# A change to a kernel

A Trainium2 kernel in raw Bass. Each change is traced through the code before it is run; then its result is given, and at the end why.

## The inputs

From the reference program:

~~~python
kernel_name = 'mk_prb_d2_jaxref_r4_139f95'
~~~

The reference program's inputs, by name, type and shape:

~~~text
L0_attn_x: float32 [4, 1024, 256]
L0_attn_W_qkv: float32 [256, 768]
L0_attn_b_qkv: float32 [768]
L0_attn_W_out: float32 [256, 256]
L0_attn_b_out: float32 [256]
L0_ffn_Wq: float32 [256, 256]
L0_ffn_routers: float32 [255, 256]
L0_ffn_leaf_keys: float32 [256, 256]
L0_ffn_leaf_values: float32 [256, 256]
L0_ffn_Wout_w: float32 [256, 256]
L0_ffn_Wout_b: float32 [256]
L1_attn_W_kqv: float32 [256, 768]
L1_attn_b_kqv: float32 [768]
L1_attn_W_o: float32 [256, 256]
L1_attn_b_o: float32 [256]
L1_ffn_router_w: float32 [256, 8]
L1_ffn_gate_w: float32 [8, 256, 256]
L1_ffn_up_w: float32 [8, 256, 256]
L1_ffn_down_w: float32 [8, 256, 256]
L1_ffn_shared_gate_w: float32 [256, 512]
L1_ffn_shared_up_w: float32 [256, 512]
L1_ffn_shared_down_w: float32 [512, 256]
~~~

## The kernel

This version passes the check below. Parts that the changes do not touch are left out, as marked.

~~~python
from contextlib import ExitStack
import concourse.bass as bass
from concourse import mybir
F32 = mybir.dt.float32
BF16 = mybir.dt.bfloat16
F32R = mybir.dt.float32r
ACT = mybir.ActivationFunctionType
ALU = mybir.AluOpType
AX = mybir.AxisListType
P = 128
B, T, D = 4, 1024, 256
N = B * T
NT = N // P
TB = T // P
KD = D // P
H, DK = 16, 16
NODE = 255
DEPTH = 8
E, ES = 8, 2
EA = E + ES
FF = 256
C = 512
NC_ = T // C
EPS = 1e-5
SCALE = 1.0 / DK ** 0.5
# ... lines 26 to 28 left out
G4 = 4
NG = H // G4
PAIRS = [(0, 0), (0, 1), (1, 0), (1, 1), (0, 2), (2, 0)]
ROWS = len(PAIRS) * DK
ROWS_M = ROWS + 3
class Steps:
# ... lines 35 to 40 left out
    def enter(self, i, per):
        self.outer.append((self.at, self.n))
        self.at, self.n = self.at + self.n + i * per, 0
    def leave(self, count, per):
        assert self.n == per, (self.n, per)
        self.at, self.n = self.outer.pop()
        self.n += count * per
def spread(main, other):
    merged, k = [], 0
    for i, item in enumerate(main):
        merged.append(item)
        upto = len(other) * (i + 1) // len(main)
        merged += other[k:upto]
        k = upto
    return merged
steps = [(qc, kt) for qc in range(NC_) for kt in range(4 * (qc + 1))]
units = [(hh, i, part) for hh in range(G4) for i in range(TB) for part in range(1 + (i >= 4))]
NS_, NU = len(steps), len(units)
AT = NU // 8
# ... lines 60 to 67 stand in the diff
        for t in range(NS_):
            found = []
            if g + 1 < NG:
                found = [("A", g + 1, u) for u in range(AT * t, min(NU, AT * t + AT))]
                if AT * t < NU <= AT * t + AT:
                    found.append(("N", g + 1, 0))
            more = t + 1 < NS_
            order += found[0:2] + [("S0", g, t + 1)] * more + found[2:3] + [("S1", g, t + 1)] * more
            order += found[3:4] + [("PV", g, t)] + found[4:]
# ... lines 77 to 88 stand in the diff
        back, more = j > 0, j + 1 < TB
        for e in ("K0", "H0", "K0L", "H1", "K1", "H2", "T0", "K1A", "H3", "T1", "H4", "H5", "T1L", "T2",
                  "H6", "H7", "T3", "H8", "H9", "H10"):
            if e[0] == "H":
                order.append((e, j))
            elif e[0] == "K" and back:
                order.append((e, j - 1))
            elif e[0] == "T" and more:
                order.append((e, j + 1))
    return order + [(e, TB - 1) for e in ("K0", "K0L", "K1", "K1A")]
def expert_order():
    order = []
    for q in range(NQ + 2):
        for e, lag in (("G", 0), ("X", 1), ("U", 0), ("D", 2), ("M", 0)):
            if 0 <= q - lag < NQ:
                order.append((e, q - lag))
    return order
ATTENTION, TILES, EXPERTS = attention_order(), tile_order(), expert_order()
BOTH = spread(EXPERTS, TILES)
USES = [e for e in TILES if e[0] in ("T1", "T2", "T3", "K0", "K1")]
TILE_USE = {e: n for n, e in enumerate(USES)}
# ... lines 110 to 115 stand in the diff
def build(nc, x, w_qkv, b_qkv, w_out, b_out0, wq, routersT, leafT, woutT, wout_b, w_kqv, b_kqv, b_kq, w_o,
          b_o, router_w, w_gate, w_up, w_down, out):
    ctx = ExitStack()
    with ctx:
        def sb(name, shape, dt=F32):
            return ctx.enter_context(nc.sbuf_tensor(name, shape, dt))
        xs = sb("xs", [P, NT, D])
        wqkv_r = sb("wqkv_r", [P, 2, KD, 3 * D], F32R)
        rq_r = sb("rq_r", [P, 2, KD, D], F32R)
        wout_r = sb("wout_r", [P, 2, KD, D], F32R)
        lw_r = sb("lw_r", [P, 2, KD, D], F32R)
        wkqv_r = sb("wkqv_r", [P, 2, KD, 3 * D], F32R)
        wo_r = sb("wo_r", [P, 2, KD, D], F32R)
        rw_r = sb("rw_r", [P, 2, KD, E], F32R)
        rw_s = sb("rw_s", [P, KD, E])
# ... lines 131 to 134 left out
        ident = sb("ident", [P, P])
# ... lines 136 to 146 left out
        xbT = sb("xbT", [P, 2, KD, T], F32R)
        nmp = sb("nmp", [P, G4, TB, 2])
        nm = sb("nm", [P, TB, G4])
        nmr = sb("nmr", [P, TB, G4])
        nmb = sb("nmb", [P, TB, G4], BF16)
        ns = sb("ns", [P, TB, 3, G4])
        rc = sb("rc", [P, G4, G4])
        LG = sb("LG", [P, TB, E])
        LP = sb("LP", [P, TB, E])
        CMB = sb("CMB", [P, TB, E])
# ... lines 157 to 164 left out
        free, pieces = [0], []
        def take(shape, dt=F32, rows=P):
            words = 1
            for n in shape:
                words *= n
            if dt == BF16:
                words //= 2
            pieces.append(nc.alloc_sbuf_tensor_at(f"piece{len(pieces)}", [rows, *shape], dt, offset=base + 4 * free[0]))
            free[0] += (words + 7) // 8 * 8
            assert free[0] <= AREA, free[0]
            return pieces[-1][(slice(None),) * (1 + len(shape))]
# ... lines 176 to 181 stand in the diff
        ctxN = take([TB, D])
        CA = take([C])
        NR = take([T], BF16, rows=3 * G4)
        cT8 = take([T], rows=E)
# ... lines 186 to 192 stand in the diff
        cb = [take([T]) for _ in range(2)]
        SG = [take([C]) for _ in range(2)]
        HS = [take([C]) for _ in range(2)]
        HF = [take([C]) for _ in range(2)]
        h_at = free[0]
        HR = [take([2, C], F32R) for _ in range(4)]
        tiles_at = free[0]
        free[0] = h_at
        YT = take([KD, NC_, C])
        free[0] = tiles_at
        prod = take([H, H, DK])
        qkv = [take([H, 3, DK]) for _ in range(2)]
        gates = [take([D]) for _ in range(2)]
        xn = [take([D]) for _ in range(2)]
        xnT = [take([2, KD, P], F32R) for _ in range(2)]
# ... lines 208 to 211 left out
        ctx0 = [take([H, DK]) for _ in range(2)]
        tree = [take([2 ** l]) for l in range(1, DEPTH)]
        leaf = [take([D // 2, 2]) for _ in range(2)]
        clT = [take([2, 4, P], F32R) for _ in range(2)]
        free[0] = 0
        wq_s, rT_s, lT_s, wwT_s = (take([KD, D]) for _ in range(4))
        wqkv_s, wkqv_s = (take([KD, 3 * D]) for _ in range(2))
        wout_s, wo_s = (take([KD, D]) for _ in range(2))
        eraw = [take([KD, 3 * FF]) for _ in range(2)]
        ehl = [take([2, KD, 3 * FF], F32R) for _ in range(2)]
        assert free[0] <= tiles_at
        free[0] = tiles_at
# ... lines 224 to 226 left out
        PS = ctx.enter_context(nc.psum_tensor("PS", [P, 8, C], F32))
        ACC, TILE = 3, 7
        scr_parts = nc.dram_tensor("scr_parts", (4, P, 3, T), BF16).ap()
        scr_ones = nc.dram_tensor("scr_ones", (3 * G4, T), BF16).ap()
        scr_cmb = nc.dram_tensor("scr_cmb", (EA, T), F32).ap()
        scr_w = nc.dram_tensor("scr_w", (EA, P, 2, KD, 3 * FF), F32).ap()
        s = {name: ctx.enter_context(nc.semaphore(name)) for name in (
            "folds_loaded x_loaded others_loaded w_loaded const_done fold_done high_done low_done brow_loaded "
            "bsum_ready blow_ready bias_ready ones_stored consts_ready eraw0 eraw1 ehigh_done elow_done e_stored0 e_stored1 "
            "d_step p_step "
            "var_ready rstd_ready xn_ready xT_done xhigh_ready xlow_ready half_ready proj1_done "
            "proj2_done qkv_ready tanh_done gate_ready mulp_done part_reduced shifted probs_ready "
# ... lines 239 to 250 stand in the diff
        def W(eng, name, b, per, c):
            if c > 0:
                eng.wait_ge(s[name] if isinstance(name, str) else name, b * per + c)
        block = ctx.enter_context(nc.Block())
        @block.sync
        def _(sp):
            xv = x.rearrange("(n p) d -> p n d", p=P)
            wv = lambda w: w.rearrange("(k p) n -> p k n", p=P)
            row = lambda a: a.rearrange("(o n) -> o n", o=1)
            sp.dma_start(xs[:, 0:TB, :], xv[:, 0:TB, :]).then_inc(s["x_loaded"], 16)
            for dst, src in ((wq_s, wq), (rT_s, routersT), (lT_s, leafT), (wwT_s, woutT)):
                sp.dma_start(dst, wv(src)).then_inc(s["folds_loaded"], 16)
            for o, src in ((0, b_qkv), (3 * D, b_out0), (6 * D, wout_b), (5 * D, b_o)):
                sp.dma_start(braw[:, o:o + src.shape[0]], row(src)).then_inc(s["brow_loaded"], 16)
            sp.dma_start(braw[:, 4 * D:5 * D], row(b_kqv)[:, 2 * D:3 * D]).then_inc(s["brow_loaded"], 16)
            for dst, src in ((wqkv_s, w_qkv), (wout_s, w_out), (wkqv_s, w_kqv), (wo_s, w_o), (rw_s[:, :, :], router_w)):
                sp.dma_start(dst, wv(src)).then_inc(s["w_loaded"], 16)
            sp.dma_start(bkq[:, :], b_kq).then_inc(s["w_loaded"], 16)
            sp.wait_ge(s["consts_ready"], 1)
            sp.dma_start(scr_ones, NR).then_inc(s["ones_stored"], 16)
            for c in range(NC_):
                sp.dma_start(scr_cmb[E:EA, c * C:(c + 1) * C], plain_ones).then_inc(s["ones_stored"], 16)
            for e in range(EA + 1):
                if e < EA:
                    if e >= 2:
                        sp.wait_ge(s["elow_done"], e - 1)
                    for o, w in enumerate((w_gate, w_up, w_down)):
                        sp.dma_start(eraw[e % 2][:, :, o * FF:(o + 1) * FF], wv(w[e])).then_inc(eraw_loaded[e % 2], 16)
                if e == 1:
                    for i in range(1, B):
                        sp.dma_start(xs[:, i * TB:(i + 1) * TB, :], xv[:, i * TB:(i + 1) * TB, :]).then_inc(s["others_loaded"], 16)
                if e >= 1:
                    sp.wait_ge(s["elow_done"], e)
                    sp.dma_start(scr_w[e - 1], ehl[(e - 1) % 2].bitcast(F32)).then_inc(e_stored[(e - 1) % 2], 16)
            def attention(b):
                def store_parts(n):
                    W(sp, "parts_ready", b, 8, 4 * n + 4)
                    for blk in KQ_ORDER[2 * n:2 * n + 2]:
                        sp.dma_start(scr_parts[blk], parts[:, blk, :, :]).then_inc(s["parts_stored"], 16)
# ... lines 290 to 308 stand in the diff
                store_parts(1)
# ... lines 310 to 319 stand in the diff
                sp.dma_start(cb[slot], src).then_inc(ec[slot], 16)
            def experts(b):
                W(sp, "pv_done", b, NG * NS_, NG * NS_)
                W(sp, "cmb_stored", b, 16, 16)
                for e in range(2):
                    load_cb(e, e)
                for e in range(2, EA):
                    W(sp, "hf_ready", b, NQ, 4 * (e - 1))
                    load_cb(e, e % 2)
                W(sp, "y_added", b, TB, TB)
                ov = out.rearrange("(b n p) d -> b p n d", p=P, b=B)
                sp.dma_start(ov[bass.ds(b, 1), :, :, :].rearrange("o p n d -> p (o n) d"),
                             xs[:, bass.ds(b * TB, TB), :]).then_inc(s["stored"], 16)
            for slot in range(2):
                sp.wait_ge(e_stored[slot], 16 * (EA // 2))
            with sp.Fori(0, B - 1) as b:
# ... lines 336 to 339 left out
            sp.wait_ge(s["stored"], B * 16)
        @block.gpsimd
        def _(pool):
            G = nc.gpsimd
            step = Steps(pool, s["p_step"])
            step.did(G.memset(ident[:, :], 0.0))
            step.did(G.affine_select(out=ident[:, :], in_=ident[:, :], compare_op=ALU.not_equal, fill=1.0,
                                     base=0, pattern=[[-1, P]], channel_multiplier=1))
            G.memset(NR, 1.0)
# ... lines 349 to 358 left out
            G.tensor_scalar(identb[:, :], ident[:, :], 1.0, None, ALU.mult).then_inc(s["const_done"], 1)
# ... lines 360 to 363 left out
            def tile(kind, j, bt):
# ... lines 365 to 368 left out
                if h < len(SHARE):
# ... lines 370 to 373 left out
                    i = G.tensor_tensor(prod[:, a:z, :, :], q[:, a:z, :].unsqueeze(2).to_broadcast([P, z - a, H, DK]),
                                        k.unsqueeze(1).to_broadcast([P, z - a, H, DK]), ALU.mult)
# ... lines 376 to 378 left out
                for l in levels:
# ... lines 380 to 387 left out
                    to = leaf[sl] if l == DEPTH - 1 else tree[l].rearrange("p (n c) -> p n c", c=2)
                    step.did(G.tensor_tensor(to[:, :, 1], tree[l - 1], g[:, m - 1:2 * m - 1], ALU.mult))
                    i = G.tensor_tensor(to[:, :, 0], tree[l - 1], to[:, :, 1], ALU.subtract)
# ... lines 391 to 394 left out
                if 6 <= h < 6 + len(SHARE):
# ... lines 396 to 399 left out
                    i = G.tensor_tensor(prod[:, a:z, :, :], prob[:, a:z, :].unsqueeze(2).to_broadcast([P, z - a, DK, H]),
                                        v.rearrange("p g d -> p d g").unsqueeze(1).to_broadcast([P, z - a, DK, H]), ALU.mult)
                    if h - 6 == len(SHARE) - 1:
                        i.then_inc(s["mulp_done"], 1)
            def expert(kind, q, b):
                if kind != "M":
# ... lines 406 to 421 left out
            def both(b, events):
                for kind, n in events:
                    if kind[0] in "THK":
                        tile(kind, n, b + 1)
                    else:
                        expert(kind, n, b)
            def start(b):
# ... lines 429 to 435 stand in the diff
            pool.wait_ge(s["blow_ready"], 1)
            G.dma_start(bias_r[1:2, :], blow.bitcast(F32)).then_inc(s["bias_ready"], 16)
            power(1, 0)
            for kind, j in TILES:
                tile(kind, j, 0)
            per = TB * (1 + 2 * (DEPTH - 2) + 1)
            for slot in range(2):
# ... lines 443 to 454 left out
        def _(dve):
            V = nc.vector
            step = Steps(dve, s["d_step"])
            def low(to, whole, high):
                return V.tensor_tensor(to, whole, high.bitcast(F32), ALU.subtract)
            def norm_stats(tile0, sl, first=0):
                lo = sl * TB
                V.memset(pause[:, :], 0.0)
                for j in range(first, TB):
                    i = V.bn_stats(st[:, lo + j, :], xs[:, tile0 + j, :])
# ... lines 465 to 469 left out
                V.tensor_scalar(var[:, lo:lo + TB], mv[:, lo:lo + TB, 1], EPS, None, ALU.add).then_inc(s["var_ready"], 1)
# ... lines 471 to 475 left out
            V.tensor_tensor(braw[:, 3 * D:4 * D], braw[:, 3 * D:4 * D], braw[:, 6 * D:7 * D], ALU.add).then_inc(s["bsum_ready"], 1)
            dve.wait_ge(s["high_done"], 1)
            low(blow, braw[:, 0:6 * D], bias_r[0:1, :]).then_inc(s["blow_ready"], 1)
            for n, (r, w) in enumerate(((wqkv_r, wqkv_s), (wout_r, wout_s), (wkqv_r, wkqv_s), (wo_r, wo_s), (rw_r, rw_s[:, :, :]))):
                dve.wait_ge(s["high_done"], n + 2)
                low(r[:, 1, :, :], w, r[:, 0, :, :])
            dve.wait_ge(s["high_done"], 7)
            low(rq_r[:, 1, :, :], PS[:, 0:2, 0:D], rq_r[:, 0, :, :])
            low(lw_r[:, 1, :, :], PS[:, 2:4, 0:D], lw_r[:, 0, :, :]).then_inc(s["low_done"], 1)
            def tile(kind, j, bt):
                sl = j % 2
                q, k, v = (qkv[sl][:, :, i, :] for i in range(3))
                def scores(a, z):
                    return V.tensor_tensor(prod[:, a:z, :, :], q[:, a:z, :].unsqueeze(2).to_broadcast([P, z - a, H, DK]),
                                           k.unsqueeze(1).to_broadcast([P, z - a, H, DK]), ALU.mult)
                def values(a, z):
                    return V.tensor_tensor(prod[:, a:z, :, :], prob[:, a:z, :].unsqueeze(2).to_broadcast([P, z - a, DK, H]),
                                           v.rearrange("p g d -> p d g").unsqueeze(1).to_broadcast([P, z - a, DK, H]), ALU.mult)
                def summed(a, z):
                    return V.tensor_reduce(att[:, a:z, :], prod[:, a:z, :, :], AX.X, ALU.add)
                if kind == "T0":
                    W(dve, "xT_done", bt, TB, j - 1)
                    V.tensor_scalar(xn[sl], xs[:, bt * TB + j, :], mv[:, j, 0:1], rstd[:, j:j + 1],
                                    ALU.subtract, ALU.mult).then_inc(s["xn_ready"], 1)
                elif kind == "T1L":
                    W(dve, "xhigh_ready", bt, TB, j + 1)
                    i = low(xnT[sl][:, 1, :, :], PS[:, TILE, 0:D].rearrange("p (k t) -> p k t", k=KD), xnT[sl][:, 0, :, :])
                    i.then_inc(s["xlow_ready"], 1)
                elif kind == "H0":
                    W(dve, "qkv_ready", bt, TB, j + 1)
                    step.did(scores(*OWN[0]))
                elif kind == "H1":
                    step.did(scores(*OWN[1]))
                elif kind == "H2":
                    summed(*OWN[0])
                elif kind == "H3":
                    summed(*OWN[1])
                elif kind in ("H4", "H10"):
# ... lines 514 to 517 left out
                    if kind == "H10":
                        W(dve, "backT_done", bt, TB, j - 1)
                        V.tensor_tensor(ctx0[sl], att, mx.unsqueeze(2).to_broadcast([P, H, DK]), ALU.mult).then_inc(s["ctx_ready"], 1)
                elif kind == "H5":
                    step.did(V.tensor_reduce(mx, att, AX.X, ALU.max))
                    V.tensor_tensor(att, att, mx.unsqueeze(2).to_broadcast([P, H, H]), ALU.subtract).then_inc(s["shifted"], 1)
                elif kind == "H6":
                    W(dve, "probs_ready", bt, TB, j + 1)
                    step.did(V.tensor_reduce(sums, prob, AX.X, ALU.add))
                    V.reciprocal(mx, sums)
                    if j > 0:
                        V.bn_stats(st[:, TB + j - 1, :], xs[:, bt * TB + (j - 1), :])
                    step.did(values(*OWN[0]))
                elif kind == "H7":
                    step.did(values(*OWN[1]))
                elif kind == "H8":
                    summed(*OWN[0])
                elif kind == "H9":
                    summed(*OWN[1])
                elif kind == "K0L":
                    W(dve, "chigh_ready", bt, TB, j + 1)
                    i = low(clT[sl][:, 1, :, :], PS[:, TILE, :].rearrange("p (k t) -> p k t", k=4), clT[sl][:, 0, :, :])
                    i.then_inc(s["clow_ready"], 1)
                elif kind == "K1A":
                    W(dve, "out_done", bt, TB, j + 1)
                    V.tensor_tensor(xs[:, bt * TB + j, :], PS[:, TILE, 0:D], xs[:, bt * TB + j, :], ALU.add).then_inc(s["x2_done"], 1)
            def expert(kind, q, b):
                if kind == "M":
# ... lines 546 to 549 left out
                elif kind == "X":
                    W(dve, "hhigh_ready", b, NQ, q + 1)
                    low(HR[q % 4][:, 1, :], HF[q % 2], HR[q % 4][:, 0, :]).then_inc(s["hlow_ready"], 1)
            def both(b, events):
# ... lines 554 to 558 left out
                for j in range(TB):
                    W(dve, "yT_done", b, TB, j + 1)
                    V.tensor_tensor(xs[:, b * TB + j, :], PS[:, j % 2, 0:D], xs[:, b * TB + j, :], ALU.add).then_inc(s["y_added"], 1)
            def attention(b, more):
# ... lines 563 to 565 left out
                for j in range(TB):
                    W(dve, "lnT_done", b, TB, j - 1)
                    V.tensor_scalar(xn2[j % 2][:, :], xs[:, b * TB + j, :], mv[:, TB + j, 0:1], rstd[:, TB + j:TB + j + 1],
# ... lines 569 to 572 left out
                for u in range(8):
                    blk, c = KQ_ORDER[u // 2], u % 2
                    to = [parts[:, blk, p, c * C:(c + 1) * C] for p in range(3)]
                    W(dve, "kq_evac", b, 8, u + 1)
                    step.did(V.tensor_copy(to[0], XF[u % 2]))
                    step.did(V.tensor_tensor(RR, XF[u % 2], to[0], ALU.subtract))
                    step.did(V.tensor_copy(to[1], RR))
                    V.tensor_tensor(to[2], RR, to[1], ALU.subtract).then_inc(s["parts_ready"], 1)
                    if u < 7:
                        W(dve, "parts_ready", b, 8, u + 1)
                for kind, g, u in ATTENTION:
                    if kind == "A":
                        hh, i, part = units[u]
                        w = min(C, (i + 1) * P - part * C)
                        W(dve, "a_scored", b, NG * NU, g * NU + u + 1)
                        V.tensor_reduce(nmp[:, hh, i, part:part + 1], PS[:, u % 2, 0:w], AX.X, ALU.max).then_inc(s["a_maxed"], 1)
                    elif kind == "N":
                        W(dve, "a_maxed", b, NG * NU, (g + 1) * NU)
                        W(dve, "nsT_done", b, 2 * NG, 2 * g)
# ... lines 592 to 598 left out
                        V.tensor_tensor(ns[:, :, 2, :], nmr[:, :, :], nmb[:, :, :], ALU.subtract).then_inc(s["ns_ready"], 1)
                    elif kind == "STATS":
                        if more:
                            norm_stats((b + 1) * TB, 0)
                    elif kind == "R":
# ... lines 604 to 608 left out
                        step.did(V.tensor_reduce(lsum[:, :], LP[:, :, :], AX.X, ALU.add))
# ... lines 610 to 618 left out
                            i = V.match_replace(out=CMB[:, j, :], in_to_replace=rep8[:, j, :], in_values=LP[:, j, :], imm_value=0.0)
                        step.did(i)
                        V.tensor_tensor(CMB[:, :, :], LP[:, :, :], CMB[:, :, :], ALU.subtract).then_inc(s["cmb_ready"], 1)
                    elif kind == "CT":
                        k = 2 * g + u
                        W(dve, "ctxT_done", b, 2 * NG, k + 1)
                        got = PS[:, 2, :].rearrange("p (q h e) -> p q h e", q=4, h=G4)
                        step.did(V.reciprocal(rc[:, :, :], got[:, :, :, DK]))
# ... lines 627 to 646 stand in the diff
                tile(kind, j, 0)
                if i in marks:
                    e = marks.index(i)
                    dve.wait_ge(s["ehigh_done"], e + 1)
                    low(ehl[e % 2][:, 1, :, :], eraw[e % 2], ehl[e % 2][:, 0, :, :]).then_inc(s["elow_done"], 1)
            dve.wait_ge(s["others_loaded"], 16 * (B - 1))
            for slot in range(2):
                dve.wait_ge(e_stored[slot], 16 * (EA // 2))
            per = 4 + 8 * 3 + NG * 5 + 7 + 2 * NG + 6 * TB
# ... lines 656 to 664 left out
        def _(act):
            A = nc.scalar
            def tile(kind, j, bt):
                sl = j % 2
                if kind == "T1":
                    W(act, "xT_done", bt, TB, j + 1)
                    W(act, "proj2_done", bt, TB, j - 1)
                    A.copy(xnT[sl][:, 0, :, :], PS[:, TILE, 0:D].rearrange("p (k t) -> p k t", k=KD)).then_inc(s["xhigh_ready"], 1)
                elif kind == "T2":
# ... lines 674 to 677 left out
                    A.copy(t[:, 0:C], PS[:, TILE, :]).then_inc(s["half_ready"], 1)
                elif kind == "T3":
                    W(act, "proj2_done", bt, TB, j + 1)
                    t = qkv[sl].rearrange("p h c d -> p (h c d)")
                    A.copy(t[:, C:3 * D], PS[:, TILE, 0:3 * D - C]).then_inc(s["qkv_ready"], 1)
                    W(act, "leaf_ready", bt, TB, j - 1)
                    A.activation(gates[sl][:, 0:NODE], PS[:, TILE, D:D + NODE], ACT.Tanh, scale=0.5).then_inc(s["tanh_done"], 1)
                    W(act, "tanh_done", bt, TB, j + 1)
                    A.activation(gates[sl][:, 0:NODE], gates[sl][:, 0:NODE], ACT.Copy, scale=0.5, bias=0.5).then_inc(s["gate_ready"], 1)
                elif kind == "H5":
                    W(act, "shifted", bt, TB, j + 1)
                    W(act, "ctx_ready", bt, TB, j)
                    A.activation(prob, att, ACT.Exp, scale=SCALE).then_inc(s["probs_ready"], 1)
                elif kind == "K0":
                    W(act, "backT_done", bt, TB, j + 1)
                    W(act, "out_done", bt, TB, j - 1)
                    A.copy(clT[sl][:, 0, :, :], PS[:, TILE, :].rearrange("p (k t) -> p k t", k=4)).then_inc(s["chigh_ready"], 1)
            def expert(kind, q, b):
                if kind == "G":
                    W(act, "gu_done", b, 2 * NQ, 2 * q + 1)
                    W(act, "hs_ready", b, NQ, q - 1)
                    A.activation(SG[q % 2], PS[:, (2 * q) % 3, :], ACT.Silu).then_inc(s["silu_done"], 1)
                elif kind == "X":
                    W(act, "hf_ready", b, NQ, q + 1)
                    W(act, "y_done", b, NQ, q - 3)
                    A.copy(HR[q % 4][:, 0, :], HF[q % 2]).then_inc(s["hhigh_ready"], 1)
            def both(b, events):
# ... lines 705 to 710 left out
                A.copy(YT[:, 0, :, :], PS[:, ACC:ACC + 2, :])
                A.copy(YT[:, 1, :, :], PS[:, ACC + 2:ACC + 4, :]).then_inc(s["y_evac"], 1)
            def attention(b):
                for j in range(TB):
                    W(act, "lnT_done", b, TB, j + 1)
                    A.copy(xbT[:, 0, :, j * P:(j + 1) * P], PS[:, 4 + j % 2, 0:D].rearrange("p (k t) -> p k t", k=KD)).then_inc(s["bhigh_ready"], 1)
                for u in range(8):
                    W(act, "kq_done", b, 8, u + 1)
                    W(act, "parts_ready", b, 8, u - 1)
                    blk = KQ_ORDER[u // 2]
                    A.activation(XF[u % 2], PS[:, u % 4, :], ACT.Identity, bias=bkq[:, blk:blk + 1]).then_inc(s["kq_evac"], 1)
                for j in range(TB):
                    W(act, "v_done", b, TB, j + 1)
                    if j == 0:
                        W(act, "aug_ready", b, 1, 1)
# ... lines 726 to 740 stand in the diff
                    elif kind in ("S0", "S1"):
                        w, p = q_span(*steps[u])[1], int(kind[1])
                        if p == 0:
                            W(act, "pv_done", b, NG * NS_, g * NS_ + u - 1)
                        W(act, "s_scored", b, 2 * NG * NS_, 2 * (g * NS_ + u) + p + 1)
                        A.activation(PT[u % 2][:, 2 * p:2 * p + 2, 0:w], PS[:, 3 + 2 * p:5 + 2 * p, 0:w], ACT.Exp,
                                     scale=SCALE).then_inc(s["p_ready"], 1)
                    elif kind == "CE":
                        k = 2 * g + u
# ... lines 750 to 759 stand in the diff
            for r, w in ((wqkv_r, wqkv_s), (wout_r, wout_s), (wkqv_r, wkqv_s), (wo_r, wo_s), (rw_r, rw_s[:, :, :])):
                A.copy(r[:, 0, :, :], w).then_inc(s["high_done"], 1)
            act.wait_ge(s["fold_done"], 1)
            A.copy(rq_r[:, 0, :, :], PS[:, 0:2, 0:D])
            A.copy(lw_r[:, 0, :, :], PS[:, 2:4, 0:D]).then_inc(s["high_done"], 1)
            marks = [i for i, e in enumerate(TILES) if e[0] in ("H0", "H7")][:EA]
            for i, (kind, j) in enumerate(TILES):
                tile(kind, j, 0)
                if i in marks:
# ... lines 769 to 772 left out
                    A.copy(ehl[e % 2][:, 0, :, :], eraw[e % 2]).then_inc(s["ehigh_done"], 1)
# ... lines 774 to 781 left out
        def _(pe):
            M = nc.tensor
            def three(to, left, right, start, stop=True, blocks=range(KD)):
                passes = [(k, a, z) for k in blocks for a, z in ((0, 0), (0, 1), (1, 0))]
                for n, (k, a, z) in enumerate(passes):
                    last = M.matmul(to, left(a, k), right(z, k), start=start and n == 0, stop=stop and n + 1 == len(passes))
                return last
            def bias(to, at, n):
                M.matmul(to, ones_r[:, :], bias_r[:, at:at + n], start=True, stop=False)
            pe.wait_ge(s["folds_loaded"], 64)
            for bank, left, right in ((0, wq_s, rT_s), (2, lT_s, wwT_s)):
                for m in range(KD):
                    for k in range(KD):
                        last = M.matmul(PS[:, bank + m, 0:D], left[:, k, m * P:(m + 1) * P], right[:, k, :], start=k == 0, stop=k == KD - 1)
            last.then_inc(s["fold_done"], 1)
# ... lines 797 to 801 left out
            def tile(kind, j, bt):
# ... lines 803 to 808 left out
                if kind == "T1":
                    W(pe, "xn_ready", bt, TB, j + 1)
                    for k in range(KD):
                        last = M.transpose(PS[:, TILE, k * P:(k + 1) * P], xn[sl][:, k * P:(k + 1) * P], ident[:, :])
                    last.then_inc(s["xT_done"], 1)
                elif kind in ("T2", "T3"):
                    left = lambda a, k: xnT[sl][:, a, k, :]
                    if kind == "T2":
                        W(pe, "xlow_ready", bt, TB, j + 1)
                        bias(PS[:, TILE, :], BQKV, C)
                        three(PS[:, TILE, :], left, lambda z, k: wqkv_r[:, z, k, 0:C], False).then_inc(s["proj1_done"], 1)
                    else:
                        bias(PS[:, TILE, 0:D], BQKV + C, D)
                        three(PS[:, TILE, 0:D], left, lambda z, k: wqkv_r[:, z, k, C:3 * D], False)
                        three(PS[:, TILE, D:2 * D], left, lambda z, k: rq_r[:, z, k, :], True).then_inc(s["proj2_done"], 1)
                elif kind == "K0":
# ... lines 825 to 827 left out
                    for k in range(4):
                        a = (c, lf)[k // 2]
                        last = M.transpose(PS[:, TILE, k * P:(k + 1) * P], a[:, k % 2 * P:(k % 2 + 1) * P], ident[:, :])
                    last.then_inc(s["backT_done"], 1)
                elif kind == "K1":
                    W(pe, "clow_ready", bt, TB, j + 1)
                    to = PS[:, TILE, 0:D]
                    bias(to, BOUT, D)
                    three(to, lambda a, k: clT[sl][:, a, k, :], lambda z, k: wout_r[:, z, k, :], False, stop=False)
                    three(to, lambda a, k: clT[sl][:, a, 2 + k, :], lambda z, k: lw_r[:, z, k, :], False).then_inc(s["out_done"], 1)
            def expert(kind, q, b):
                v, f = divmod(q, 2)
                e, c = divmod(v, 2)
                if kind in ("G", "U"):
# ... lines 842 to 847 left out
                    three(PS[:, n % 3, :], lambda a, k: ww[e % 2][:, a, k, o:o + P], lambda z, k: xbT[:, z, k, c * C:(c + 1) * C],
                          True).then_inc(s["gu_done"], 1)
                elif kind == "D":
                    W(pe, "hlow_ready", b, NQ, q + 1)
                    for m in range(KD):
                        last = three(PS[:, ACC + 2 * m + c, :], lambda a, k: ww[e % 2][:, a, k, 2 * FF + m * P:2 * FF + (m + 1) * P],
                                     lambda z, k: HR[q % 4][:, z, :], e == 0 and f == 0, stop=e == EA - 1 and f == 1, blocks=[f])
                    last.then_inc(s["y_done"], 1)
            def both(b, events):
# ... lines 857 to 862 left out
                for j in range(TB):
                    W(pe, "y_added", b, TB, j - 1)
                    for m in range(KD):
                        last = M.transpose(PS[:, j % 2, m * P:(m + 1) * P], YT[:, m, j // 4, (j % 4) * P:(j % 4 + 1) * P], ident[:, :])
                    last.then_inc(s["yT_done"], 1)
            def attention(b):
                for j in range(TB):
                    W(pe, "ln_ready", b, TB, j + 1)
                    W(pe, "blow2_ready", b, TB, j - 1)
                    for k in range(KD):
                        last = M.transpose(PS[:, 4 + j % 2, k * P:(k + 1) * P], xn2[j % 2][:, k * P:(k + 1) * P], ident[:, :])
                    last.then_inc(s["lnT_done"], 1)
                for u in range(8):
# ... lines 876 to 879 left out
                    three(PS[:, u % 4, :], lambda a, k: wkqv_r[:, a, k, m * P:(m + 1) * P], lambda z, k: xbT[:, z, k, c * C:(c + 1) * C],
                          True).then_inc(s["kq_done"], 1)
                for j in range(TB):
                    W(pe, "v_evac", b, TB, j - 1)
                    left = lambda a, k: xbT[:, a, k, j * P:(j + 1) * P]
                    to = PS[:, 4 + j % 2, 0:D]
                    bias(to, BV, D)
                    three(to, left, lambda z, k: wkqv_r[:, z, k, 2 * D:3 * D], False)
# ... lines 888 to 900 stand in the diff
                                        start=True, stop=not diag)
# ... lines 902 to 908 stand in the diff
                            if c == 1:
                                W(pe, "nr_ready", b, 2 * NG, 2 * g + 1)
# ... lines 911 to 917 stand in the diff
                            W(pe, "cmbT_ready", b, 2, c)
                            for j in range(4):
                                last = M.transpose(PS[0:E, 2, j * P:(j + 1) * P], CMB[:, 4 * c + j, :], ident[:, :])
                            last.then_inc(s["cmbT_done"], 1)
                    elif kind in ("S0", "S1"):
                        qc, kt = steps[u]
# ... lines 924 to 930 stand in the diff
                            last = M.matmul(PS[:, 3 + hh, 0:w], K[0:ROWS_M, hh, kt * P:(kt + 1) * P], Q[0:ROWS_M, hh, q0:q0 + w],
                                            start=True, stop=not diag)
                            if diag:
                                last = M.matmul(PS[:, 3 + hh, 0:P], identb[:, :], mask_t[:, :], start=False, stop=True)
                        last.then_inc(s["s_scored"], 1)
                    elif kind == "PV":
                        qc, kt = steps[u]
                        q0, w = q_span(qc, kt)
                        W(pe, "p_ready", b, 2 * NG * NS_, 2 * (g * NS_ + u) + 2)
                        if kt == 0:
                            W(pe, "c_evac", b, 2 * NG, 2 * g + qc)
                            if g == 0:
                                W(pe, "v_evac", b, TB, TB)
                        for hh in range(G4):
                            last = M.matmul(PS[32 * hh:32 * hh + 32, 7, q0 - qc * C:q0 - qc * C + w], vaug[:, kt, g * G4 + hh, :],
                                            PT[u % 2][:, hh, 0:w], start=kt == 0, stop=kt == 4 * qc + 3)
                        last.then_inc(s["pv_done"], 1)
                    elif kind == "CT":
                        k = 2 * g + u
                        W(pe, "c_evac", b, 2 * NG, k + 1)
                        W(pe, "cn_done", b, 2 * NG, k)
                        W(pe, "nr_ready", b, 2 * NG, 2 * min(NG, g + 1 + u))
                        W(pe, "cmbT_ready", b, 2, 2)
# ... lines 954 to 973 stand in the diff
            with pe.Fori(0, B - 1) as b:
                attention(b)
                both(b, BOTH)
            attention(B - 1)
            both(B - 1, EXPERTS)
def kernel(**inputs):
    import numpy as np
# ... lines 981 to 983 left out
    blocks = lambda w: np.stack([w[:, i * FF:(i + 1) * FF] for i in range(ES)])
    laid = {
        "x": a["L0_attn_x"].reshape(N, D),
        "w_qkv": a["L0_attn_W_qkv"], "b_qkv": a["L0_attn_b_qkv"],
        "w_out": a["L0_attn_W_out"], "b_out0": a["L0_attn_b_out"],
        "wq": a["L0_ffn_Wq"], "routersT": np.pad(a["L0_ffn_routers"].T, ((0, 0), (0, 1))), "leafT": a["L0_ffn_leaf_values"].T,
        "woutT": a["L0_ffn_Wout_w"].T, "wout_b": a["L0_ffn_Wout_b"],
        "w_kqv": a["L1_attn_W_kqv"], "b_kqv": a["L1_attn_b_kqv"],
        "b_kq": a["L1_attn_b_kqv"][:2 * D].reshape(4, P).T,
# ... lines 993 to 1000 left out
    out = nc.dram_tensor("out_0", (N, D), F32, kind="ExternalOutput").ap()
    build(nc, *aps, out)
    r = run_bass_kernel_spmd(nc, [{f"in_{k}": v for k, v in laid.items()}], core_ids=[0])
    return r.results[0]["out_0"].reshape(B, T, D)
~~~

## The check

Each version is built for the chip and then run in the instruction-level simulator with its race detector on. The run must end, and the outputs must be finite and agree with the reference within bounds. A version can fail by a data race, a semaphore race, a deadlock, NaN or inf, wrong values, a read of memory that it has not written, or a refusal by the build. The simulator fills memory that was never written with NaN and refuses most reads of bytes that still belong to an earlier tile.

## Change 1, to the kernel above

~~~diff
--- before.py
+++ after.py
@@ -60,8 +60,12 @@
 KQ_ORDER = [0, 2, 1, 3]
 NV = NC_ * EA
 NQ = 2 * NV
+def outputs(first, end):
+    return [(e, 0, j - lag) for j in range(first, end + 1) for e, lag in (("O1", 0), ("O3", 1), ("O2", 0), ("O4", 1))
+            if first <= j - lag < end]
 def attention_order():
-    order = [("A", 0, u) for u in range(NU)] + [("N", 0, 0), ("R", 0, 0)]
+    order = [("A", 0, u) for u in range(NU)] + [("N", 0, 0), ("NT", 0, 0), ("R", 0, 0)]
+    early = outputs(0, TB // 2)
     pending = None
     for g in range(NG):
         order += [("S0", g, 0), ("S1", g, 0)]
@@ -77,12 +81,19 @@
             if pending:
                 order.append(pending)
                 pending = None
+            if AT * (t - 1) < NU <= AT * t and g + 1 < NG:
+                order.append(("NT", g + 1, 0))
+            if g + 1 == NG and t >= 5:
+                order += early[:3]
+                del early[:3]
             if t + 1 == NS_ or steps[t + 1][0] != steps[t][0]:
                 order.append(("CE", g, steps[t][0]))
                 pending = ("CT", g, steps[t][0])
             if g == 0 and t == 0:
                 order.append(("STATS", 0, 0))
-    return order + [pending]
+            if g == 0 and t == 2:
+                order.append(("RT", 0, 0))
+    return order + early + [pending] + outputs(TB // 2, TB)
 def tile_order():
     order = [(e, 0) for e in ("T0", "T1", "T1L", "T2", "T3")]
     for j in range(TB):
@@ -110,6 +121,10 @@
 LAST_READ = {"T1": "xlow_ready", "T2": "half_ready", "T3": "tanh_done", "K0": "clow_ready", "K1": "x2_done"}
 OWN = [(HP, HP + (H - HP + 1) // 2), (HP + (H - HP + 1) // 2, H)]
 SHARE = [(h, min(HP, h + 2)) for h in range(0, HP, 2)]
+def output_banks(u):
+    if u <= TB // 2:
+        return 0, 1, u
+    return (0, 3)[u % 2], (1, 4)[u % 2], u - 1
 def q_span(qc, kt):
     first = max(qc * C, kt * P)
     return first, (qc + 1) * C - first
@@ -176,6 +191,13 @@
         parts = take([4, 3, T], BF16)
         QS = [take([G4, T], BF16) for _ in range(2)]
         KS = [take([G4, T], BF16) for _ in range(2)]
+        rest_at, free[0] = free[0], 0
+        QS.append(take([G4, T], BF16))
+        KS.append(take([G4, T], BF16))
+        assert free[0] <= 4 * 3 * T // 2
+        free[0] = 4 * 3 * T // 2 + G4 * T // 2
+        cT = [take([2, KD, P], F32R) for _ in range(2)]
+        free[0] = rest_at
         pt_at = free[0]
         PT = [take([G4, C]) for _ in range(2)]
         vaug = take([TB, H, 32])
@@ -186,7 +208,6 @@
         free[0] = pt_at
         XF = [take([C]) for _ in range(2)]
         RR = take([C])
-        cT = [take([2, KD, P], F32R) for _ in range(2)]
         free[0] = 0
         ww = [take([2, KD, 3 * FF], F32R) for _ in range(2)]
         assert free[0] <= 3 * 4 * T // 2
@@ -239,12 +260,12 @@
             "leaf_ready ctx_ready backT_done chigh_ready clow_ready out_done x2_done "
             "aug_ready ln_ready lnT_done bhigh_ready blow2_ready kq_done kq_evac parts_ready "
             "parts_stored v_done v_evac lshifted lprobs_ready cmb_ready cmbT_done cmbT_ready "
-            "cmb_stored stack0 stack1 neg0 neg1 a_scored a_maxed ns_ready nsT_done nr_ready "
+            "cmb_stored stack0 stack1 stack2 neg0 neg1 neg2 a_scored a_maxed ns_ready nsT_done nr_ready "
             "s_scored p_ready pv_done c_evac ctxT_done cn_done woT_done wohigh_ready wolow_ready "
             "wo_done wo_added "
             "ew0 ew1 ec0 ec1 gu_done silu_done hs_ready hf_ready hhigh_ready hlow_ready y_done "
             "y_evac yT_done y_added stored").split()}
-        stack, neg = [s["stack0"], s["stack1"]], [s["neg0"], s["neg1"]]
+        stack, neg = [s["stack0"], s["stack1"], s["stack2"]], [s["neg0"], s["neg1"], s["neg2"]]
         eraw_loaded = [s["eraw0"], s["eraw1"]]
         e_stored = [s["e_stored0"], s["e_stored1"]]
         ew, ec = [s["ew0"], s["ew1"]], [s["ec0"], s["ec1"]]
@@ -290,19 +311,19 @@
                 def load_stack(g):
                     if g % 2 == 0:
                         W(sp, "parts_stored", b, 64, 32 * (g // 2) + 32)
-                    W(sp, "pv_done", b, NG * NS_, NS_ * (g - 1))
+                    W(sp, "pv_done", b, NG * NS_, NS_ * (g - 2))
                     p0 = (g % 2) * G4 * DK
                     for dst, base, side in ((KS, 0, 1), (QS, 2, 0)):
                         for r, pair in enumerate(PAIRS):
                             src = scr_parts[base + g // 2, p0:p0 + G4 * DK, pair[side], :]
-                            sp.dma_start(dst[g % 2][r * DK:(r + 1) * DK, :, :],
-                                         src.rearrange("(h d) t -> d h t", d=DK)).then_inc(stack[g % 2], 16)
-                    if g < 2:
+                            sp.dma_start(dst[g % 3][r * DK:(r + 1) * DK, :, :],
+                                         src.rearrange("(h d) t -> d h t", d=DK)).then_inc(stack[g % 3], 16)
+                    if g < 3:
                         sp.dma_start(KS[g][ROWS:ROWS_M, :, :], scr_ones.rearrange("(p h) t -> p h t", h=G4)).then_inc(stack[g], 16)
                 def load_neg(g):
                     W(sp, "nr_ready", b, 2 * NG, 2 * g + 2)
                     for p in range(3):
-                        sp.dma_start(QS[g % 2][ROWS + p:ROWS + p + 1, :, :], NR[p * G4:(p + 1) * G4, :]).then_inc(neg[g % 2], 16)
+                        sp.dma_start(QS[g % 3][ROWS + p:ROWS + p + 1, :, :], NR[p * G4:(p + 1) * G4, :]).then_inc(neg[g % 3], 16)
                 store_parts(0)
                 load_stack(0)
                 load_stack(1)
@@ -310,10 +331,10 @@
                 load_neg(0)
                 W(sp, "cmbT_ready", b, 2, 2)
                 sp.dma_start(scr_cmb[0:E, :], cT8).then_inc(s["cmb_stored"], 16)
+                load_stack(2)
                 load_neg(1)
-                load_stack(2)
+                load_stack(3)
                 load_neg(2)
-                load_stack(3)
                 load_neg(3)
             def load_cb(e, slot):
                 src = scr_cmb[bass.ds(e, 1), :].partition_broadcast(P).rearrange("p o t -> p (o t)")
@@ -429,7 +450,7 @@
                 W(pool, "ln_ready", b, TB, 1)
                 rest(0)
                 G.memset(vaug[:, :, :, DK:32], 1.0).then_inc(s["aug_ready"], 1)
-                W(pool, "parts_stored", b, 64, 64)
+                W(pool, "pv_done", b, NG * NS_, 3 * NS_)
                 rest(1)
                 for e in range(2):
                     load_weights(e)
@@ -627,20 +648,17 @@
                         V.tensor_tensor(ctxN[:, 4 * u:4 * u + 4, g * G4 * DK:(g + 1) * G4 * DK].rearrange("p q (h d) -> p q h d", d=DK),
                                         got[:, :, :, 0:DK], rc[:, :, :].unsqueeze(3).to_broadcast([P, 4, G4, DK]),
                                         ALU.mult).then_inc(s["cn_done"], 1)
-                for j in range(TB):
-                    W(dve, "wohigh_ready", b, TB, j + 1)
-                    low(cT[j % 2][:, 1, :, :], PS[:, 2 + j % 2, 0:D].rearrange("p (k t) -> p k t", k=KD),
-                        cT[j % 2][:, 0, :, :]).then_inc(s["wolow_ready"], 1)
-                    if j >= 1:
-                        wo_add(b, j - 1)
-                wo_add(b, TB - 1)
+                    elif kind == "O2":
+                        W(dve, "wohigh_ready", b, TB, u + 1)
+                        low(cT[u % 2][:, 1, :, :], PS[:, output_banks(u)[0], 0:D].rearrange("p (k t) -> p k t", k=KD),
+                            cT[u % 2][:, 0, :, :]).then_inc(s["wolow_ready"], 1)
+                    elif kind == "O4":
+                        W(dve, "wo_done", b, TB, u + 1)
+                        V.tensor_tensor(xs[:, b * TB + u, :], PS[:, output_banks(u)[1], 0:D], xs[:, b * TB + u, :], ALU.add).then_inc(s["wo_added"], 1)
             def low_xb(b, j):
                 W(dve, "bhigh_ready", b, TB, j + 1)
                 t = slice(j * P, (j + 1) * P)
                 low(xbT[:, 1, :, t], PS[:, 4 + j % 2, 0:D].rearrange("p (k t) -> p k t", k=KD), xbT[:, 0, :, t]).then_inc(s["blow2_ready"], 1)
-            def wo_add(b, j):
-                W(dve, "wo_done", b, TB, j + 1)
-                V.tensor_tensor(xs[:, b * TB + j, :], PS[:, 4 + j % 2, 0:D], xs[:, b * TB + j, :], ALU.add).then_inc(s["wo_added"], 1)
             dve.wait_ge(s["rstd_ready"], 1)
             marks = [i for i, e in enumerate(TILES) if e[0] in ("H1", "H8")][:EA]
             for i, (kind, j) in enumerate(TILES):
@@ -726,15 +744,16 @@
                     A.copy(vaug[:, j, :, 0:DK], PS[:, 4 + j % 2, 0:D].rearrange("p (h d) -> p h d", d=DK))
                     A.copy(LG[:, j, :], PS[:, 4 + j % 2, D:D + E]).then_inc(s["v_evac"], 1)
                 for kind, g, u in ATTENTION:
-                    if kind == "N":
+                    if kind == "NT":
                         for c in range(2):
                             W(act, "nsT_done", b, 2 * NG, 2 * g + c + 1)
-                            if c == 0:
-                                W(act, neg[(g - 1) % 2], b, 96, 48 * ((g - 1) // 2 + 1))
+                            if c == 0 and g > 0:
+                                W(act, neg[g - 1], b, 48 * (1 + (g == 1)), 48)
                             A.copy(NR[:, c * C:(c + 1) * C], PS[0:3 * G4, 2, :]).then_inc(s["nr_ready"], 1)
                     elif kind == "R":
                         W(act, "lshifted", b, 1, 1)
                         A.activation(LP[:, :, :], LP[:, :, :], ACT.Exp).then_inc(s["lprobs_ready"], 1)
+                    elif kind == "RT":
                         for c in range(2):
                             W(act, "cmbT_done", b, 2, c + 1)
                             A.copy(cT8[:, c * C:(c + 1) * C], PS[0:E, 2, :]).then_inc(s["cmbT_ready"], 1)
@@ -750,10 +769,10 @@
                         W(act, "pv_done", b, NG * NS_, g * NS_ + (4 if u == 0 else NS_))
                         W(act, "ctxT_done", b, 2 * NG, k)
                         A.copy(CA, PS[:, 7, :]).then_inc(s["c_evac"], 1)
-                for j in range(TB):
-                    W(act, "woT_done", b, TB, j + 1)
-                    W(act, "wo_done", b, TB, j - 1)
-                    A.copy(cT[j % 2][:, 0, :, :], PS[:, 2 + j % 2, 0:D].rearrange("p (k t) -> p k t", k=KD)).then_inc(s["wohigh_ready"], 1)
+                    elif kind == "O1":
+                        W(act, "woT_done", b, TB, u + 1)
+                        W(act, "wo_done", b, TB, u - 1)
+                        A.copy(cT[u % 2][:, 0, :, :], PS[:, output_banks(u)[0], 0:D].rearrange("p (k t) -> p k t", k=KD)).then_inc(s["wohigh_ready"], 1)
             act.wait_ge(s["bsum_ready"], 1)
             A.copy(bias_r[0:1, :], braw[:, 0:6 * D]).then_inc(s["high_done"], 1)
             act.wait_ge(s["w_loaded"], 6 * 16)
@@ -888,13 +907,13 @@
                     three(PS[:, 4 + j % 2, D:D + E], left, lambda z, k: rw_r[:, z, k, :], True).then_inc(s["v_done"], 1)
                 W(pe, "kq_evac", b, 8, 8)
                 for kind, g, u in ATTENTION:
-                    Q, K = QS[g % 2], KS[g % 2]
+                    Q, K = QS[g % 3], KS[g % 3]
                     if kind == "A":
                         hh, i, part = units[u]
                         w = min(C, (i + 1) * P - part * C)
                         if u == 0:
                             n = 16 * 2 * len(PAIRS)
-                            W(pe, stack[g % 2], b, 2 * n + 16, n * (g // 2 + 1) + 16)
+                            W(pe, stack[g % 3], b, n + 16 + n * (g % 3 == 0), n + 16 + n * (g == 3))
                         W(pe, "a_maxed", b, NG * NU, g * NU + u - 1)
                         diag = (i + 1) * P - part * C <= C
                         last = M.matmul(PS[:, u % 2, 0:w], Q[0:ROWS, hh, i * P:(i + 1) * P], K[0:ROWS, hh, part * C:part * C + w],
@@ -902,7 +921,7 @@
                         if diag:
                             last = M.matmul(PS[:, u % 2, w - P:w], identb[:, :], mask_n[:, :], start=False, stop=True)
                         last.then_inc(s["a_scored"], 1)
-                    elif kind == "N":
+                    elif kind == "NT":
                         W(pe, "ns_ready", b, NG, g + 1)
                         W(pe, "cn_done", b, 2 * NG, 2 * (g - 1) + 1)
                         for c in range(2):
@@ -911,7 +930,7 @@
                             for j in range(4):
                                 last = M.transpose(PS[0:3 * G4, 2, j * P:(j + 1) * P], ns[:, 4 * c + j, :, :].rearrange("p a h -> p (a h)"), ident[:, :])
                             last.then_inc(s["nsT_done"], 1)
-                    elif kind == "R":
+                    elif kind == "RT":
                         W(pe, "cmb_ready", b, 1, 1)
                         W(pe, "nr_ready", b, 2 * NG, 2)
                         for c in range(2):
@@ -924,7 +943,7 @@
                         q0, w = q_span(qc, kt)
                         p = int(kind[1])
                         if u == 0 and p == 0:
-                            W(pe, neg[g % 2], b, 96, 48 * (g // 2 + 1))
+                            W(pe, neg[g % 3], b, 48 * (1 + (g % 3 == 0)), 48 * (g // 3 + 1))
                         W(pe, "p_ready", b, 2 * NG * NS_, 2 * (g * NS_ + u) + p - 1)
                         for hh in (2 * p, 2 * p + 1):
                             diag = q0 == kt * P
@@ -954,20 +973,18 @@
                         for j in range(4):
                             last = M.transpose(PS[:, 2, j * P:(j + 1) * P], CA[:, j * P:(j + 1) * P], ident[:, :])
                         last.then_inc(s["ctxT_done"], 1)
-                W(pe, "cn_done", b, 2 * NG, 2 * NG)
-                for j in range(TB + 1):
-                    if j < TB:
-                        W(pe, "wolow_ready", b, TB, j - 1)
+                    elif kind == "O1":
+                        W(pe, "cn_done", b, 2 * NG, 2 * (NG - 1) + 1 + u // 4)
+                        W(pe, "wolow_ready", b, TB, output_banks(u)[2])
                         for k in range(KD):
-                            last = M.transpose(PS[:, 2 + j % 2, k * P:(k + 1) * P], ctxN[:, j, k * P:(k + 1) * P], ident[:, :])
+                            last = M.transpose(PS[:, output_banks(u)[0], k * P:(k + 1) * P], ctxN[:, u, k * P:(k + 1) * P], ident[:, :])
                         last.then_inc(s["woT_done"], 1)
-                    if j > 0:
-                        i = j - 1
-                        W(pe, "wolow_ready", b, TB, i + 1)
-                        W(pe, "wo_added", b, TB, i - 1)
-                        to = PS[:, 4 + i % 2, 0:D]
+                    elif kind == "O3":
+                        W(pe, "wolow_ready", b, TB, u + 1)
+                        W(pe, "wo_added", b, TB, output_banks(u)[2])
+                        to = PS[:, output_banks(u)[1], 0:D]
                         bias(to, BO, D)
-                        three(to, lambda a, k: cT[i % 2][:, a, k, :], lambda z, k: wo_r[:, z, k, :], False).then_inc(s["wo_done"], 1)
+                        three(to, lambda a, k: cT[u % 2][:, a, k, :], lambda z, k: wo_r[:, z, k, :], False).then_inc(s["wo_done"], 1)
                 W(pe, "wo_added", b, TB, TB)
             for kind, j in TILES:
                 tile(kind, j, 0)
~~~

### Trace

1. Hunks, in order.
- `outputs`, `attention_order`: new events NT, RT and O1–O4; tiles 0–3 are interleaved into group 3 from t=5.
- `output_banks`: banks 0/1 for u≤4, then 3/4 and 0/1 alternately.
- Allocation: `QS[2]`, `KS[2]` at offset 0; `cT` moved; its old `take` removed.
- Semaphores `stack2`, `neg2` added.
- SP: slots `g % 3`, `pv_done` wait `NS_*(g-2)`, ones rows for `g < 3`, load order changed.
- Pool: the `parts_stored` wait becomes `pv_done` at `3*NS_`.
- DVE, ACT, PE: output loops become O events; N/R transposes move to NT/RT; `stack` and `neg` counts change.

2. Constants. NG=4, NS_=12, NU=4·12=48, AT=6, ROWS=96. A units fill t=0..7. N falls at t=7 (42<48≤48) and NT at t=8 (`AT*(t-1) < NU <= AT*t`). CE(g,0) falls at t=3, CT(g,0) after PV t=4, CE(g,1) at t=11, and CT(g,1) after the next group's PV t=0.

3. Layout in words. `parts` 0–6144. `QS[0]` 6144–8192, `QS[1]` 8192–10240, `KS[0]` and `KS[1]` up to 14336. `QS[2]` 0–2048 and `KS[2]` 2048–4096 lie over `parts` (blocks of 1536 words: 0, 1 and part of 2); the assert 4096≤6144 holds. `cT` starts at 6144+2048=8192, 2×512 words, inside `QS[1]`. No space grows.

4. Does `load_stack(2)` overwrite `parts` too early? It waits `parts_stored` for `32*(g//2)+32`=64, all four stores complete. Those stores followed `parts_ready` 4 (the first two) and 8 (the last two), so the DVE writes are behind it. In the next batch DVE writes `parts` after `kq_evac`, which follows PE's `kq_done`, issued after all group-2 matmuls in PE order. Pool's `load_weights` fills `ww` (from offset 0, at most 6144 words) now after `pv_done` 36. That is the last PV of group 2, which follows all its S and A matmuls, and the skill page "PSUM — Partial Sum Buffer" states that matmuls complete in program order. The body of `rest(1)` is left out.

5. `stack` counts, n=192. Slot 0: g=0 gives 192+16, g=3 gives 192, so 400 per batch; waits 208 and 400. Slots 1 and 2 give 208 each; per 208, wait 208. Can g=3 increments meet the 208 wait? `load_stack(3)` waits `pv_done` 12, which PE raises after passing that wait, so no. That same wait frees `QS[0]`/`KS[0]`. The ones rows of `KS[0]` survive, since g=3 writes rows 0:96 only. `KS[2]` gets its ones each batch through `g < 3`.

6. `neg` counts. `neg0`: 96 per batch; PE waits 48 (g=0) and 96 (g=3). ACT waits `neg[g-1]` with per 96 for g=1 and 48 otherwise, count 48, which agrees. `load_neg(3)` needs `nr_ready` 8, which comes after ACT's NT(1) wait and after PE's g=0 wait, so 48 is unambiguous. Dropping the g=0 wait: the previous batch's `neg0` 96 was awaited by PE at S0(3,0), and ACT follows through `s_scored`. `NR` is free.

7. SP order and deadlock. `load_neg(0)` needs NT(0), placed before R. `cmbT_ready` 2 comes from RT at g=0, t=2, which needs only S steps fed by `neg0` and A(1) fed by `load_stack(1)`, both issued already. `load_stack(2)` has count 0, so `W` skips the wait. `load_neg(1)` needs NT(1) at g=0, t=8. `load_stack(3)` needs PV(0,11), which needs nothing later on SP. `load_neg(2)` needs NT(2), which needs `stack2`, already issued. S0(1,0) needs `neg1`, already issued. No cycle exists.

8. Bank 2 users: NT, RT, CT. RT waits `nr_ready` 2 (NT(0) evacuated), and c=1 waits `cmbT_ready` 1. CT(0,0) waits `cmbT_ready` 2, produced by RT earlier at t=2, and `nr_ready` 2. NT(g') waits `cn_done` 2g'−1, the CT(g'−1,0) evacuation; for g'=1 this also puts it behind RT. CT(g,1) waits `nr_ready` 2·min(4,g+2), met by NT(g+1) at t=8. NT(0) waits `ns_ready`, which follows A maxima, and `kq_evac` 8 had already cleared bank 2.

9. `ns` reuse. DVE's N(g) waits `nsT_done` 2g, from NT(g−1), one group earlier. PE's NT(g) waits `ns_ready` g+1 from N at t=7. Both point backwards in the order.

10. Early outputs. The list is O1(0),O2(0),O1(1),O3(0),O2(1),O4(0),O1(2),O3(1),O2(2),O4(1),O1(3),O3(2),O2(3),O4(2),O3(3),O4(3): 16 events, three per step from t=5, finished at t=10, before CE(3,1). O1(u<4) waits `cn_done` 7 = CT(3,0), emitted at t=4, so all four head groups of tiles 0–3 are written. Banks 0/1 were last read by A(3) maxima. PE's NT(3) waited `ns_ready` 4, which follows `a_maxed` 192, so they are free. O1(u) waits `wolow_ready` u (DVE finished bank 0 and had waited for ACT's copy). O3(u) waits `wo_added` u for bank 1. O1(1) precedes O3(0) and needs O2(0), which is earlier. No S or PV step touches banks 0/1.

11. Is `cT` over `QS[1]` ordered? The last readers are group 1's S matmuls. ACT writes `cT` after `woT_done`, from a later PE instruction. The last DMA writer is `load_neg(1)`, awaited by PE at 48. Group 3 uses slot 0, so nothing else lands there. `cT[u%2]` reuse: ACT waits `wo_done` u−1, meaning O3(u−2) has finished, and DVE follows through `wohigh_ready`. Both halves are written before O3 reads (`wolow_ready` u+1). In the next batch `load_stack(1)` rewrites `QS[1]` after `parts_ready` 4, which follows that batch's `kq_done`, later than O3(7) on PE. `QS[1]` is fully rewritten under its own name: rows 0:96 by the stack, rows 96:99 by `load_neg(1)`.

12. Late outputs, after CT(3,1): O1(4),O2(4),O1(5),O3(4),O2(5),O4(4),O1(6),… O1(4) waits `cn_done` 8 and `wolow_ready` 4 on bank 0. O3(4) waits `wo_added` 4 on bank 1. u=5 uses banks 3/4, last read by ACT's exp of S0(3,11); PV(3,11) waited `p_ready` 96 beforehand on PE. O1(6) on bank 0 waits `wolow_ready` 5 = O2(4) done; O1(7) on bank 3 waits 6 = O2(5). O3(6) on bank 1 waits `wo_added` 5 = O4(4); O3(7) waits 6 = O4(5). ACT's copy and DVE's `low` of one bank are serialised by `wohigh_ready`. The removed `cn_done` 8 wait reappears in O1(4). Every O semaphore still counts 8 per batch.

13. Removing `cT` from the `pt_at` region ends an alias. The early O4 updates `xs` tiles of batch b, whose layer-norm reads precede it on DVE and are tied through `ln_ready`→PE→`wo_done`. DVE's `per` step count is unchanged, since no `step.did` moved in or out. The removed Pool wait on `parts_stored` is implied by `pv_done` 36 through `stack2`, whose DMAs followed that wait.

14. Weighing. The semaphore totals agree, all waits point backwards in `ATTENTION`, and each bank and alias handover has a closing wait. The riskiest new access is `load_weights` writing `ww` over `QS[2]`/`KS[2]`, closed by `W(pool, "pv_done", b, NG * NS_, 3 * NS_)`. Next is `cT` over `QS[1]`, closed by `woT_done`. The remaining risk lies in the omitted lines. The forecast is a pass.

Verdict before the run: it passes the check (chance of passing: 77 in 100).

### Result

The version passed the check.

## Why change 1 passed

A near version failed with a data race:

~~~text
PsumBankConflict: PSUM bank conflict (core 0): Activation READ(PS) and the earlier PE WRITE(PS) both use PSUM bank 0, partitions 0-31, and nothing orders them: the earlier instruction is PE instruction #1332 and engine Activation is only synchronized with PE instructions through #1330.
Prior Instruction I-9864 :  PE Matmult out=[dt.float32@PS_set+384:[[4096, 128], [1, 128]]] in=[dt.float32@ident_set:[[128, 128], [1, 128]], dt.float32@piece12_61_set+384:[[2048, 128], [1, 128]]] start_tensor_calc=True stop_tensor_calc=True is_transpose=True tile_size=(128, 128) tile_position=(0, 0)  update:S[woT_done]++1
[cut]
~~~

From that version to this one:

~~~diff
--- before.py
+++ after.py
@@ -122,6 +122,8 @@
 OWN = [(HP, HP + (H - HP + 1) // 2), (HP + (H - HP + 1) // 2, H)]
 SHARE = [(h, min(HP, h + 2)) for h in range(0, HP, 2)]
-def half_bank(u):
-    return slice(u % 2 * D, u % 2 * D + D)
+def output_banks(u):
+    if u <= TB // 2:
+        return 0, 1, u
+    return (0, 3)[u % 2], (1, 4)[u % 2], u - 1
 def q_span(qc, kt):
     first = max(qc * C, kt * P)
@@ -649,9 +651,9 @@
                     elif kind == "O2":
                         W(dve, "wohigh_ready", b, TB, u + 1)
-                        low(cT[u % 2][:, 1, :, :], PS[:, 0, half_bank(u)].rearrange("p (k t) -> p k t", k=KD),
+                        low(cT[u % 2][:, 1, :, :], PS[:, output_banks(u)[0], 0:D].rearrange("p (k t) -> p k t", k=KD),
                             cT[u % 2][:, 0, :, :]).then_inc(s["wolow_ready"], 1)
                     elif kind == "O4":
                         W(dve, "wo_done", b, TB, u + 1)
-                        V.tensor_tensor(xs[:, b * TB + u, :], PS[:, 1, half_bank(u)], xs[:, b * TB + u, :], ALU.add).then_inc(s["wo_added"], 1)
+                        V.tensor_tensor(xs[:, b * TB + u, :], PS[:, output_banks(u)[1], 0:D], xs[:, b * TB + u, :], ALU.add).then_inc(s["wo_added"], 1)
             def low_xb(b, j):
                 W(dve, "bhigh_ready", b, TB, j + 1)
@@ -771,5 +773,5 @@
                         W(act, "woT_done", b, TB, u + 1)
                         W(act, "wo_done", b, TB, u - 1)
-                        A.copy(cT[u % 2][:, 0, :, :], PS[:, 0, half_bank(u)].rearrange("p (k t) -> p k t", k=KD)).then_inc(s["wohigh_ready"], 1)
+                        A.copy(cT[u % 2][:, 0, :, :], PS[:, output_banks(u)[0], 0:D].rearrange("p (k t) -> p k t", k=KD)).then_inc(s["wohigh_ready"], 1)
             act.wait_ge(s["bsum_ready"], 1)
             A.copy(bias_r[0:1, :], braw[:, 0:6 * D]).then_inc(s["high_done"], 1)
@@ -974,12 +976,12 @@
                     elif kind == "O1":
                         W(pe, "cn_done", b, 2 * NG, 2 * (NG - 1) + 1 + u // 4)
-                        W(pe, "wolow_ready", b, TB, u - 1)
+                        W(pe, "wolow_ready", b, TB, output_banks(u)[2])
                         for k in range(KD):
-                            last = M.transpose(PS[:, 0, half_bank(u)][:, k * P:(k + 1) * P], ctxN[:, u, k * P:(k + 1) * P], ident[:, :])
+                            last = M.transpose(PS[:, output_banks(u)[0], k * P:(k + 1) * P], ctxN[:, u, k * P:(k + 1) * P], ident[:, :])
                         last.then_inc(s["woT_done"], 1)
                     elif kind == "O3":
                         W(pe, "wolow_ready", b, TB, u + 1)
-                        W(pe, "wo_added", b, TB, u - 1)
-                        to = PS[:, 1, half_bank(u)]
+                        W(pe, "wo_added", b, TB, output_banks(u)[2])
+                        to = PS[:, output_banks(u)[1], 0:D]
                         bias(to, BO, D)
                         three(to, lambda a, k: cT[u % 2][:, a, k, :], lambda z, k: wo_r[:, z, k, :], False).then_inc(s["wo_done"], 1)
~~~

The weakest place was PSUM banks 0 and 1, which output tiles 0–4 reuse back to back. `output_banks(u)` returns `0, 1, u` for them. `W(pe, "wolow_ready", b, TB, output_banks(u)[2])` therefore holds tile u's transposes until DVE's `low` of tile u−1 is done, and that `low` waited for ACT's copy through `wohigh_ready`. `wo_added` at count u guards bank 1 the same way. The looser count u−1 applies only to tiles 5–7, which alternate between banks 3/4 and 0/1.

The near version split one bank by `half_bank(u)` and waited for u−1. For tile 1 that count is 0, so `W` emits nothing. I-9864 raises `woT_done`, reads offset 384 and writes columns 384–511 of bank 0, so it is tile 1's second transpose (256+128). ACT was synchronised only through #1330, and the write is #1332. The message as shown does not name the ACT read, but the numbers identify it. Tile 1's copy waits for the `woT_done` increment of #1332 itself. #1330, two PE instructions earlier, is tile 0's last transpose, so the read is tile 0's copy of columns 0–255.

The rule comes from the message and from the Trainium skill page "PSUM — Partial Sum Buffer": two engines on one bank and quadrant collide even on disjoint columns. The near version's code has the same gap on bank 1, but the message shown does not report it.

On a chip. No chip run of this version is shown, and a pass in the simulator leaves that open.

The trace in hindsight. Step 10 decided it: "O1(u) waits `wolow_ready` u" is the wait that the near version lacked. Step 12 checked the alternating banks correctly.

Step 6 has one false premise: "Dropping the g=0 wait". The old count was `48 * ((g - 1) // 2 + 1)` = 0 at g=0, so `W` emitted no wait and none was dropped.

Step 14 ranked the `ww` and `cT` aliases first, while the near run points to the bank 0 handover. Step 4 left `rest(1)` and `load_weights` unseen, and step 13's step count rested partly on left-out lines. The pass settles those doubts for the simulator only.

To carry over. When consecutive tiles are moved into one PSUM bank, check that the PE write for tile u waits for the last reader of tile u−1, because disjoint columns of one bank and quadrant still conflict. Within one quadrant, a lag-two wait alone is safe only where the tiles alternate between banks.
